# A change to a kernel

A Trainium2 kernel in Tile for eight cores. Each change is traced through the code before it is run; then its result is given, and at the end why.

## The inputs

From the reference program:

~~~python
kernel_name = 'mk_xattn_ffn_d2_seqx_r8_8f30dc'
~~~

The reference program's inputs, by name, type and shape, before any split over the cores:

~~~text
x: bfloat16 [8, 128, 512]
ctx_4096: bfloat16 [8, 128, 512]
mask_Bx1x4096_ff1: bfloat16 [8, 1, 512]
mask_1x1xSxS2_ff0: bfloat16 [1, 1, 128, 128]
L0_xattn_Wq: bfloat16 [64, 128]
L0_xattn_bq: bfloat16 [64]
L0_xattn_Wk: bfloat16 [64, 128]
L0_xattn_bk: bfloat16 [64]
L0_xattn_Wv: bfloat16 [64, 128]
L0_xattn_bv: bfloat16 [64]
L0_xattn_Wo: bfloat16 [128, 64]
L0_xattn_bo: bfloat16 [128]
L0_ffn_w_gate: bfloat16 [1376, 512]
L0_ffn_w_up: bfloat16 [1376, 512]
L0_ffn_w_down: bfloat16 [512, 1376]
L1_xattn_Wq: bfloat16 [4096, 512]
L1_xattn_Wk: bfloat16 [1024, 512]
L1_xattn_Wv: bfloat16 [1024, 512]
L1_xattn_Wo: bfloat16 [512, 4096]
L1_xattn_q_norm_w: bfloat16 [128]
L1_xattn_k_norm_w: bfloat16 [128]
L1_ffn_w12: bfloat16 [1024, 512]
L1_ffn_b12: bfloat16 [1024]
L1_ffn_w3: bfloat16 [512, 512]
L1_ffn_b3: bfloat16 [512]
~~~

## The kernel

This version passes the check below. Parts that the changes do not touch are left out, as marked.

~~~python
import numpy as np
import ml_dtypes
from concourse import mybir
from concourse import bass
from concourse.libnrt import ArmIdentity
from concourse.kernels.custom_comms.operand import get_peer_info
F32 = mybir.dt.float32
BF = mybir.dt.bfloat16
A = mybir.AluOpType
AF = mybir.ActivationFunctionType
X = mybir.AxisListType.X
G = [list(range(8))]
AX = ("core_a", "core_b", "hbm")
EPS = 1e-5
def input_shard_spec():
    return {
        "x": (AX, None, None),
        "ctx_4096": (AX, None, None),
        "mask_Bx1x4096_ff1": (AX, None, None),
        "L0_ffn_w_gate": (AX, None),
        "L0_ffn_w_up": (AX, None),
        "L0_ffn_w_down": (AX, None),
# ... lines 23 to 30 left out
def consts():
    sel = np.zeros((64, 8, 512), dtype=np.float32)
    for h in range(8):
        sel[h, h, :] = -1.0
    return sel.astype(ml_dtypes.bfloat16)
LAT = {("T", "V"): 0.19, ("T", "S"): 0.2, ("V", "T"): 0.08, ("V", "S"): 0.13, ("V", "P"): 0.15, ("S", "V"): 0.15,
# ... lines 37 to 39 left out
CAPS = {"A": 2, "B": 2, "C": 1, "D": 2, "E": 1, "sqq": 3, "big": 2, "nm": 2, "pr": 3, "prT": 3, "rs": 4}
FREE = {"T": 4.4, "S": 4.2, "V": 4.4, "P": 6.7, "M": 10.2}
UNITS = [(0, 0, 2), (0, 2, 2), (0, 4, 4), (1, 0, 4), (1, 4, 4), (2, 0, 4), (2, 4, 4), (3, 0, 4), (3, 4, 2), (3, 6, 2)]
PRIO = {
    'Mb12': 50.3, 'Mb3': -11.15, 'Mb_d': 7.71, 'Mb_g': 76.16, 'Mb_kv': -16.54, 'Mb_o0': -18.66, 'Mb_o1': 10.36, 'Mb_q0': 9.22, 'Mb_q1': -1.73,
    'Mb_u': 26.91, 'Mb_w12': -18.65, 'Mb_w3': 10.37, 'Mw12': 36.91, 'Mw3': -53.31, 'Mwo': -14.14, 'Mwq': -74.64, 'Pb12': 0.0, 'Pb3': 33.04,
    'Pb_d': 17.01, 'Pb_g': -82.13, 'Pb_kv': -21.51, 'Pb_o0': 16.59, 'Pb_o1': 1.7, 'Pb_q0': -16.33, 'Pb_q1': -7.43, 'Pb_u': -17.75, 'Pb_w12':
    9.94, 'Pb_w3': 37.5, 'Pw12': 31.48, 'Pw3': 67.89, 'Pwo': -25.52, 'Pwq': -20.34, 'Sex': -3.89, 'Sge': 30.17, 'Skq': 32.79, 'Sks': 50.87,
    'Skt': -27.58, 'Sr': -12.75, 'Srs': 0.04, 'Ssi': 23.92, 'Stab': 30.86, 'Sx': -31.58, 'Ta': -0.37, 'Tb': -1.7, 'Tc': 0.75, 'Tct': 44.36,
    'Tdn': -2.42, 'Te': -41.2, 'Tf': -13.33, 'Tg': 4.63, 'Tga': -36.15, 'Tht': 74.02, 'Tkm': -17.04, 'Tkq': 26.91, 'Tkt': -28.13, 'Tmt':
    -105.42, 'Tpg': -22.12, 'Tpr': -70.04, 'Tpv': -14.4, 'Tres': 49.69, 'Tsc': -52.69, 'Tup': -1.04, 'Tvm': -30.05, 'Tvp': 8.32, 'Tw2': -19.91,
    'Tw_d': -5.7, 'Tw_g': -8.4, 'Tw_kv': -3.75, 'Tw_o0': 3.9, 'Tw_o1': 30.4, 'Tw_q0': -37.31, 'Tw_q1': 6.82, 'Tw_u': -3.84, 'Tw_w12': -52.31,
    'Tw_w3': 2.99, 'Two': 46.91, 'Vag': -55.55, 'Vbn': -48.42, 'Vc0': -24.33, 'Vc1': 0.32, 'Vd': 3.15, 'Vh': -43.15, 'Vkn': 14.31, 'Vkr': 27.12,
    'Vkt': 20.29, 'Vm': -24.31, 'Vmu': 8.1, 'Vmx': -82.72, 'Vog': -14.02, 'Vot': -47.42, 'Vp': -59.46, 'Vq': -1.95, 'Vqk': -41.15, 'Vqx':
    -17.17, 'ctc': -15.34, 'he': 17.27, 'kx': -26.98, 'mq': 6.2, 'n': 10.23, 'o': 6.68, 'sq': 9.13, 'vev': -7.57, 'vxc': -41.29, 'w2c': 7.61,
# ... lines 55 to 57 left out
PACE, LOOK, TIE = 3.24, 0.06, 0.12
class Job:
    def __init__(self, name, opts, deps, emit, t0, at, like, tag, frees):
        self.name, self.opts, self.deps, self.emit, self.tag, self.frees, self.at = name, opts, deps, emit, tag, frees, at
        self.eng = self.start = self.end = None
        self.dur = min(x for _, x in opts)
        self.asap = max([t0, at] + [d.asap + d.dur + 0.15 for d in deps])
        self.key = (self.asap if like is None else like) + PRIO.get(name, 0.0)
def list_schedule(jobs):
    free = dict(FREE)
    readers, outs, need = {}, {}, {}
    for j in jobs:
        for t in j.frees:
            readers.setdefault(id(t), []).append(j)
        for d in j.deps:
            outs.setdefault(id(d), []).append(j)
        need[id(j)] = len(j.deps)
    slots = {t: [] for t in CAPS}
    ready, order = [j for j in jobs if not j.deps], []
    for j in ready:
        j.avail = [(e, dur, j.at) for e, dur in j.opts]
    while ready:
        cand = []
        for n, j in enumerate(ready):
# ... lines 82 to 88 left out
            for e, dur, t in j.avail:
                st = max(free[e], base, t)
                if best is None or st + dur < best[0] - TIE:
                    best = (st + dur, st, e, dur)
            cand.append((best[1], j.key, n, j, best))
        if not cand:
            raise ValueError("no schedule: " + " ".join(j.name for j in ready))
        lo = min(c[0] for c in cand)
        c = min((c for c in cand if c[0] <= lo + LOOK), key=lambda c: (c[1], c[2]))
        _, st, e, dur = c[4]
        j = c[3]
        j.start, j.end, j.eng = st, st + dur, e
        free[e] = j.end
        if j.tag:
            slots[j.tag].append(j)
        ready.remove(j)
        order.append(j)
        new = list(outs.get(id(j), []))
        while new:
            k = new.pop(0)
            need[id(k)] -= 1
            if k.opts[0][0] == "M":
                k.eng, k.start = "M", max(free["M"], j.end + LAT["P", "M"] + k.at)
                k.end = free["M"] = k.start + k.dur
                order.append(k)
                new += outs.get(id(k), [])
            elif not need[id(k)]:
                k.avail = [(f, dur, max([k.at] + [d.end + (0.0 if k.name == d.name == "Sx" else LAT[(d.eng, f)]) for d in k.deps])) for f, dur in k.opts]
                ready.append(k)
    assert len(order) == len(jobs)
    return order
def plan(L):
    jobs, pt, lnh = [], 0.0657, {}
    def job(name, opts, deps, fn, *a, t0=0.0, at=0.0, like=None, tag=None, frees=()):
        flex = not isinstance(opts, float)
        f = L[fn] if fn else None
        if f is None:
            emit = lambda e: None
        elif flex:
            emit = lambda e: f(*a, e)
        else:
            emit = lambda e: f(*a)
        jobs.append(Job(name, opts if flex else [(name[0], opts)], deps, emit, t0, at, like, tag, frees))
        return jobs[-1]
    jk = job("Tkq", 0.43, [], "st_kq", 1, tag="B", at=4.5)
    jq = job("Tkq", 0.43, [], "st_kq", 0, tag="B", at=4.55)
    jkt = job("Skt", 0.57, [jk], "st_kt", frees=[jk])
    jqx = job("Vqx", 0.66, [jq], "st_qx", frees=[jq])
    jkx = [job("kx", [("V", 0.27), ("S", 0.61)], [jkt], "st_kx", h) for h in range(8)]
    for i in range(9):
        job("Tdu", 0.11, [jq], "st_du", 2, like=5.0)
    wt, we, bc, mv = {}, {}, {}, {}
    def load(n, pd, md, deps, key):
        jb = bc[n] = job("P" + n, pd, deps, "st_ld", n, like=key)
        mv[n] = job("M" + n, md, [jb], None, at=1.1, like=key)
    def send(n, dep, key, sends):
        p = []
        for i, md in enumerate(sends):
            jb = job("Pb_" + n, 0.25, dep + p[-1:], "st_bc", n, i, like=key)
            p.append(jb)
            mv[n, i] = job("Mb_" + n, md, [jb], None, like=key)
            bc[n] = jb
    def bcast_d(gate):
        send("d", [we["d"], gate], 16.0, [4.0])
    def weight(n, td, vd, sd, deps, key, sends, at=0.0, tag="A", after=()):
        wt[n] = job("Tw_" + n, td, deps, "st_wt", n, tag=tag, at=at, like=key)
        we[n] = job("w_" + n, [("V", vd), ("S", sd)], [wt[n]], "st_we", n, frees=[wt[n]], like=key)
        send(n, [we[n], *after], key, sends)
    weight("kv", 0.53, 0.62, 0.9, [], 7.5, [5.8], at=7.6)
    weight("g", 0.53, 0.42, 0.62, [], 8.5, [3.9], at=8.6)
    j2 = job("Tw2", 0.2, [], "st_w2", tag="D", at=8.0)
    j2c = job("w2c", [("V", 0.28), ("S", 0.3)], [j2], "st_w2c", frees=[j2])
    jvp = job("Tvp", 0.4, [j2c], "st_vp", tag="E", at=8.4)
    jvx = job("vxc", [("V", 0.33), ("S", 0.26)], [jvp], "st_vxc", frees=[jvp])
    jr0 = job("Tres", 0.27, [jvx], "st_res", 0, tag="E")
    jr1 = job("Tres", 0.27, [jr0], "st_res", 1, at=10.5)
    weight("u", 0.53, 0.42, 0.62, [], 12.0, [3.9], at=9.0)
    jct = job("Tct", 0.26, [], "st_ct", tag="A", at=8.4, like=12.5)
    jcte = job("ctc", [("V", 0.33), ("S", 0.48)], [jct], "st_ctc", frees=[jct], like=12.6)
    weight("d", 0.75, 0.52, 0.75, [], 14.0, [], at=9.6)
    jex, jpv, jsc, jpr = [], [], [], []
    for p in range(4):
        js = [job("Tsc", 0.25, [jqx] + jkx[4 * hh : 4 * hh + 4], "st_sc", p, hh, tag="B", at=7.0) for hh in range(2)]
        jsc += js
        jm = [job("Vmx", 0.6, [js[hh]], "st_mx", p, hh, frees=[js[hh]]) for hh in range(2)]
        jt = job("Tmt", 0.08, jm, "st_mt", p, tag="A")
        jmq = job("mq", [("S", 0.16), ("V", 0.13)], [jt], "st_mq", p, frees=[jt])
        ex = []
        for hh in range(2):
            jp = job("Tpr", 0.28, [jmq] + jpr[-1:], "st_pr", p, hh, tag="D")
            jpr.append(jp)
            ex.append(job("Sex", 0.48, [jp] + ex, "st_ex", p, hh, tag="big" if hh == 0 else None, frees=[jp]))
        jex += ex
        jpv.append(job("Tpv", 0.2, ex + [jvx] + jpv[-1:], "st_pv", p, tag="C" if p == 0 else None, frees=[ex[0]]))
    tg = job("Stab", 1.28, jex, "st_tab", 0)
    og = [job("Vog", 0.55, [jpv[2]], "st_og", 0), job("Vog", 0.36, [jpv[3]], "st_og", 1, frees=[jpv[0]])]
    ge, pg, ot, wo = [], [], [], []
    for i in range(2):
        ge.append(job("Sge", 0.28 - 0.1 * i, [tg, og[i]], "st_ge", i))
        pg.append(job("Tpg", (3 - 2 * i) * 0.07, [ge[i]] + pg, "st_pg", i, tag="D" if i == 0 else None))
        ot.append(job("Vot", 0.27 - 0.12 * i, [pg[i]], "st_ot", i, at=10.5, frees=[pg[0]] if i else []))
        wo.append(job("Two", (3 - 2 * i) * 0.07, [ot[i], jr1], "st_wo", i))
    te = job("Stab", 1.28, ge, "st_tab", 1)
    def norm(l, deps, tab):
        b = job("Vbn", 0.6, deps, "st_bn", l)
        b = job("Vag", 0.07, [b], "st_ag", l)
        b = job("Srs", 0.19, [b, tab], "st_rs", l, 0)
        rs = job("Srs", 0.09, [b], "st_rs", l, 1)
        o, prev = [], [rs]
        for hf in range(2):
            prev = [job("Vh", 0.45, prev, "st_h", l, hf)]
            lnh[l] = prev[0]
            t = job("Tht", 0.14, prev, "st_ht", l, hf, tag="A")
            o.append(job("he", [("V", 0.2), ("S", 0.26)], [t], "st_he", l, hf, frees=[t]))
        return rs, o
    rs1, h1 = norm("l1", wo, te)
    t1 = h1[1].asap + 0.3
    tk = wo[1].asap
    kn, kms, kmf, ksq, krd = [], [], [], [], []
    for hf in range(2):
        km0 = job("Tkm", 0.54, [mv["kv", 0], jcte] + jsc, "st_km", hf, 0, tag="B", like=tk)
        kms.append(job("Tkm", 0.54, [km0], "st_km", hf, 1, like=tk))
        kmf.append(km0)
        ksq.append(job("Sks", 0.48, [kms[hf]], "st_ks", hf, tag="big", like=tk + 1))
        krd.append(job("Vkr", 0.6, [ksq[hf]], "st_kr", hf, frees=[ksq[hf]], like=tk + 1.5))
    k1 = job("Skq", 0.19, krd + [te], "st_kq2", 0, like=tk + 2)
    k2 = job("Skq", 0.1, [k1], "st_kq2", 1, like=tk + 2)
    for hf in range(2):
        kn.append(job("Vkn", 0.6, [k2, kms[hf], lnh["l1"]], "st_kn", hf, tag="sqq", frees=[kmf[hf]], like=t1 + 1))
    ts = job("Stab", 1.28, [rs1, k2], "st_tab", 2)
    load("wq", 0.1, 1.5, [bc["u"]], 15.0)
    jgd = job("Pgd", 0.1, [jex[3], bc["wq"]], "st_gate", 1, like=16.0)
    bcast_d(jgd)
    weight("q0", 0.53, 0.62, 0.9, [mv["wq"], bc["d"]], tk + 1, [2.92, 2.92])
    load("wo", 0.1, 1.6, [bc["q0"]], tk + 6)
    load("w12", 0.1, 0.4, [bc["wo"]], tk + 6.1)
    load("w3", 0.1, 0.2, [bc["w12"]], tk + 6.2)
    load("b12", 1.0, 0.02, [bc["w3"]], tk + 6.3)
    load("b3", 0.5, 0.02, [bc["b12"]], tk + 6.4)
    mul, sil, last = [], [], []
    for i, n in enumerate((4, 4, 3)):
        b = t1 + 2.1 * i
        jg = job("Tga", 4 * n * pt, h1 + [mv["g", 0]], "st_ga", i, tag="B", t0=b)
        ju = job("Tup", 4 * n * pt, h1 + [mv["u", 0]], "st_up", i, tag="D", t0=b + 1)
        js = job("Ssi", 0.48, [jg, ts], "st_si", i, tag="big", frees=[jg])
        mul.append(job("Vmu", 0.62, [js, ju], "st_mu", i, frees=[js, ju]))
        sil.append(js)
    dn = []
    for t in range(11):
        dn.append(job("Tdn", 4 * pt, [mul[t // 4], mv["d", 0]] + dn[-1:] + wo, "st_dn", t, t0=t1 + 6.3 + 0.26 * t))
    t2 = dn[-1].asap
    jgq = job("Pgd", 0.1, [mul[2], bc["b3"]], "st_gate", None, like=t1 + 5)
    weight("q1", 0.53, 0.62, 0.9, [mv["wq"]], t1 + 2, [2.92, 2.92], after=[jgq])
    te2 = job("Stab", 1.28, sil, "st_tab", 3)
    for hf in range(2):
        v0 = job("Tvm", 0.54, [mv["kv", 0], jcte] + jpv[-1:], "st_vm", hf, 0, tag="C", like=t2)
        v = job("Tvm", 0.54, [v0], "st_vm", hf, 1, like=t2)
        jv = job("vev", [("S", 0.48), ("V", 0.6)], [v], "st_vev", hf, frees=[v0], like=t2 + 1.0)
        last.append(jv)
    jkT = job("Tkt", 0.53, kn, "st_ktt", tag="D", frees=kn, like=t2)
    jkf = job("Vqk", 0.2, [], "st_qkf", like=t1, at=12.0)
    jkTe = job("Vkt", 0.66, [jkT, jkf], "st_kte", frees=[jkT], like=t2 + 1)
    weight("o0", 0.53, 0.62, 0.9, [mv["wo"]], t2, [2.92, 2.92], after=[bc["q1"]])
    weight("o1", 0.53, 0.62, 0.9, [mv["wo"]], t2, [2.92, 2.92], after=[bc["o0"]])
    _, h2 = norm("l2", dn, te2)
    T0 = h2[1].asap + 0.3
    weight("w12", 4 * pt, 0.33, 0.48, [mv["w12"]], T0 + 9, [2.92], tag="C")
    weight("w3", 4 * pt, 0.2, 0.26, [mv["w3"]], T0 + 12, [1.46], tag="C")
    for u, (h, r0, n) in enumerate(UNITS):
        z, b = n / 4, T0 + sum(x[2] for x in UNITS[:u]) / 4 * PACE
        ja0 = job("Ta", 2 * n * pt, h2 + [mv[f"q{h // 2}", h % 2]], "st_a", u, 0, tag="D", t0=b)
        ja = job("Ta", 2 * n * pt, [ja0], "st_a", u, 1)
        jq = job("Vq", [("V", 0.06 + 0.54 * z), ("S", 0.04 + 0.44 * z)], [ja], "st_q", u, frees=[ja0])
        jsq = job("sq", [("P", 0.12 + z), ("S", 0.07 + 0.48 * z)], [jq], "st_sq", u, tag="sqq")
        jb = job("Tb", 0.025 * n, [jsq], "st_b", u, tag="A", frees=[jsq])
        jr0 = job("Sr", 0.15, [jb], "st_r", u, 0, tag="rs", frees=[jb])
        jr = job("Sr", 0.1, [jr0], "st_r", u, 1)
        jc = job("Tc", n * pt, [jq, jkTe], "st_c", u, tag="B")
        jc0 = job("Vc0", 0.132 * n, [jc, jr], "st_c2", u, 0, tag="big")
        jc1 = job("Vc1", 0.132 * n, [jc, jr, jc0], "st_c2", u, 1, frees=[jc, jr0])
        jm = job("Vm", 0.08 + 0.52 * z, [jc1], "st_m", u, tag="nm")
        jx = []
        for i in range(n):
            jx.append(job("Sx", 0.387, [jm] + jx[-1:], "st_x", u, i, tag="pr" if i == 0 else None, frees=[jc0, jm] if i == n - 1 else []))
        jd = job("Vd", 0.09, jx, "st_d", u)
        jn = job("n", [("P", 0.14 + 0.86 * z), ("V", 0.165 * n)], [jd], "st_n", u)
        je = job("Te", n * pt, [jn], "st_e", u, tag="A", frees=[jx[0]])
        jp = job("Vp", [("V", 0.07 + 0.26 * z), ("S", 0.06 + 0.43 * z)], [je], "st_p", u, tag="prT", frees=[je])
        jf = job("Tf", n * pt, [jp] + last, "st_f", u, tag="C", frees=[jp])
        jo = job("o", [("S", 0.04 + 0.44 * z), ("V", 0.06 + 0.54 * z)], [jf], "st_o", u, frees=[jf])
        for i in range(n):
            job("Tg", 4 * pt, [jo, mv[f"o{h // 2}", h % 2]], "st_g", u, i)
    return jobs
def kernel(tc, ins, outs):
    with tc.manual_schedule():
        body(tc, ins, outs)
def body(tc, ins, outs):
    nc = tc.nc
    V, S, P, T, D = nc.vector, nc.scalar, nc.gpsimd, nc.tensor, nc.sync
# ... lines 288 to 293 left out
    ):
        def bank(tag, dt=F32):
            return ps.tile([128, 512 if dt == F32 else 1024], dt, tag=tag, name="ps" + tag,
                           bufs=1 if tag in "CE" else 2)
        def tl(pool, shape, name, dt=BF, tag=None, bufs=None):
            return pool.tile(shape, dt, name=name, **({"tag": tag} if tag else {}), **({"bufs": bufs} if bufs else {}))
# ... lines 300 to 310 left out
        with tc.collective(replica_groups=G, shared_outs=[t[:] for t in shared], sems=16) as cc:
            sems = list(cc.sems)
            def bcast(out, in_, **kw):
                r = sems.pop(0)
                i = cc.remote_dma_broadcast_einops(out, in_, remote_sem=r, **kw)
                cc.wait_inc(r, i, acquire=[out])
            def load(shape, name, src, pool=raw, eng=None, **kw):
                t = tl(pool, shape, name, **kw)
                (eng or D).dma_start(out=t[:], in_=src)
                return t
            S.preload_act_table_set("natural_log_exp_and_others")
            x_b = load([128, 512], "x_b", ins["x"][0])
            wqk = tl(raw, [128, 128], "wqk")
            D.dma_start(out=wqk[0:64, :], in_=ins["L0_xattn_Wq"][:, :])
            D.dma_start(out=wqk[64:128, :], in_=ins["L0_xattn_Wk"][:, :])
            mrow = load([1, 512], "mrow", ins["mask_Bx1x4096_ff1"][0])
            pen = mrow
            bqkb = tl(raw, [64, 2], "bqkb")
            D.dma_start(out=bqkb[:, 1:2], in_=ins["L0_xattn_bk"][:].unsqueeze(1))
            D.dma_start(out=bqkb[:, 0:1], in_=ins["L0_xattn_bq"][:].unsqueeze(1))
            epst = tl(w, [128, 1], "epst", F32)
            ones = tl(w, [128, 128], "ones")
            V.memset(ones[:], 1.0)
            V.memset(epst[:], EPS)
            qext = tl(raw, [128, 512], "qext")
            V.memset(qext[64:128], 0.0)
            for h in range(7):
                V.memset(kext[64:128, h], 0.0)
            ident = tl(w, [128, 128], "ident")
            P.memset(ident[:], 1.0)
            P.affine_select(out=ident[:], in_=ident[:], compare_op=A.is_equal, fill=0.0, base=0, pattern=[[-1, 128]], channel_multiplier=1)
            ident = ident[:]
            P.memset(kext[64:128, 7], 0.0)
            hm = tl(raw, [64, 8], "hm", F32)
            P.memset(hm[:], 1.0)
            P.affine_select(out=hm[:], in_=hm[:], compare_op=A.is_ge, fill=0.0, base=0, pattern=[[-8, 8]], channel_multiplier=1)
            P.affine_select(out=hm[:], in_=hm[:], compare_op=A.is_ge, fill=0.0, base=7, pattern=[[8, 8]], channel_multiplier=-1)
            P.affine_select(out=qext[64:96], in_=qext[64:96], compare_op=A.not_equal, fill=1.0, base=-8, pattern=[[0, 512]], channel_multiplier=1)
            P.dma_start(out=kext[64:72], in_=d_sel[0:8])
# ... lines 350 to 359 left out
            st0 = tl(w, [128, 6], "st0", F32)
            mv0 = tl(w, [128, 2], "mv0", F32)
            V.bn_stats(st0[:], x_b[:])
            V.bn_aggr(mv0[:], st0[:])
            V.tensor_scalar(pen[:], mrow[:], 0.0, -1e9, A.is_le, A.mult)
            D.dma_start(out=kext[72:73], in_=pen[:].unsqueeze(1).broadcast_to([1, 8, 512]))
# ... lines 366 to 378 left out
            D.dma_start(out=qkw_b[:, 1:2], in_=ins["L1_xattn_k_norm_w"][:].unsqueeze(1))
            def evac(out, in_, eng="S"):
                if eng == "V":
                    V.tensor_copy(out, in_)
                else:
                    S.copy(out, in_)
            def rsq(t, scale):
                S.activation(t, t, AF.Ln, bias=epst[:, 0:1], scale=scale)
                return S.activation(t, t, AF.Exp, scale=-0.5)
            def stats(src, name):
                st = tl(w, [128, 6], name + "st", F32)
                mv = tl(w, [128, 2], name + "mv", F32)
                V.bn_stats(st[:], src)
                V.bn_aggr(mv[:], st[:])
                rsq(mv[:, 1:2], 1.0)
                return mv
            def ln_T(src, name, mid=None, eng="V", early=None):
                mv = stats(src, name)
                if early:
                    early()
                h = tl(rot, [128, 512], name + "h", tag="h")
                hT = tl(rot, [128, 512], name + "T", tag="hT")
                for hf in range(2):
                    cs = slice(hf * 256, hf * 256 + 256)
                    V.tensor_scalar(h[:, cs], src[:, cs], mv[:, 0:1], mv[:, 1:2], A.subtract, A.mult)
                if mid:
                    mid()
                for hf in range(2):
                    cs = slice(hf * 256, hf * 256 + 256)
                    pb = bank("A", BF)
                    for k in range(2):
                        c = hf * 256 + k * 128
                        T.transpose(pb[:, k * 128 : k * 128 + 128], h[:, c : c + 128], ident)
                    evac(hT[:, cs], pb[:, 0:256], eng)
                return hT
            def b128(m, k):
                return m[:, k * 128 : k * 128 + 128]
            rsq(mv0[:, 1:2], 1.0)
            h0 = tl(rot, [128, 512], "h0", tag="h")
            V.tensor_scalar(h0[:], x_b[:], mv0[:, 0:1], mv0[:, 1:2], A.subtract, A.mult)
            warm = bank("C")
            def st_du(n):
                T.matmul(warm[:, 0 : n * 128].rearrange("p (a f) -> p a f", a=n), ones[:], ones[:].unsqueeze(1).broadcast_to([128, n, 128]), start=True, stop=True)
            for _ in range(7):
                st_du(4)
            pt0 = bank("D", BF)
            T.transpose(pt0[:, 0:128], wqk[:], ident)
            wT0 = tl(raw, [128, 384], "wT0")
            S.copy(wT0[:, 0:128], pt0[:, 0:128])
            for _ in range(2):
                st_du(4)
            bqk = tl(raw, [64, 2], "bqk", F32)
            V.tensor_copy(bqk[:], bqkb[:])
            mined = tl(w, [128, 11, 64], "mined")
            V.memset(mined[:, 10, :], 0.0)
            raws = {}
            b12_p = tl(raw, [128, 1024], "b12_p")
            b3_p = tl(raw, [128, 512], "b3_p")
            def st_ld(n):
                if n == "wq":
                    raws[n] = tl(raw, [128, 4, 512], n)
                    P.memset(raws[n][0:1, 0, 0:1], 0.0)
                    D.dma_start(out=raws[n][:], in_=ins["L1_xattn_Wq"][:, :].rearrange("(h p) f -> p h f", p=128))
                elif n == "wo":
                    raws[n] = tl(raw, [128, 4, 512], n)
                    P.memset(raws[n][0:1, 0, 0:1], 0.0)
# ... lines 445 to 460 left out
            def st_gate(p):
                P.tensor_copy(scr[0:1, 0:1], aT[0:1, 10, 0:1] if p is None else pTs[p][0:1, 7, 0:1])
            mine = {
                "kv": tl(w, [128, 4, 256], "minekv"),
                "g": tl(w, [128, 4, 172], "mineg"),
                "u": tl(w, [128, 4, 172], "mineu"),
# ... lines 467 to 473 left out
            def st_wt(n):
                pb = wps[n] = bank("C" if n in ("w12", "w3") else "A", BF)
                if n == "kv":
                    src = [(b128(wkv[:, t], k), 128) for k in range(4) for t in range(2)]
                elif n in "gu":
# ... lines 479 to 486 left out
                elif n[0] == "o":
                    src = [(b128(raws["wo"][:, a], int(n[1]) * 2 + h), 128) for h in range(2) for a in range(4)]
                elif n == "w12":
                    src = [(b128(raws["w12"][:], k), 128) for k in range(4)]
# ... lines 491 to 494 left out
            def st_we(n, e):
# ... lines 496 to 505 left out
                else:
                    o = mine[n][:].rearrange("p k f -> p (k f)")
                    evac(o, pb[:, 0 : o.shape[1]], e)
            def st_bc(n, i):
                if n == "kv":
                    bcast(kvT[:], mine[n][:].rearrange("p k f -> p (k f)"), repeat="R p f -> S p R f")
                elif n in "gu":
# ... lines 513 to 527 left out
            def psl(p):
                return slice(p * 128, p * 128 + 128)
            def st_kq(i):
                pkq[i] = bank("B")
                T.matmul(pkq[i][0:64, :], wT0[:, i * 64 : i * 64 + 64], h0[:], start=True, stop=True)
            def st_kt():
                S.activation(kt, pkq[1][0:64, :], AF.Identity, bias=bqk[:, 1:2])
            def st_qx():
                V.tensor_scalar(qext[0:64, :], pkq[0][0:64, :], bqk[:, 0:1], float(1 / np.sqrt(8)), A.add, A.mult)
            def st_kx(h, e):
                if e == "V":
                    V.tensor_scalar(kext[0:64, h, :], kt, hm[:, h : h + 1], None, A.mult)
                else:
                    S.activation(kext[0:64, h, :], kt, AF.Copy, scale=hm[:, h : h + 1])
            def st_sc(p, hh):
                s_ = sb[p, hh] = bank("B")
                T.matmul(s_[:].rearrange("p (h j) -> p h j", h=4), qext[:, psl(p)], kext[:, hh * 4 : hh * 4 + 4, psl(p)], start=True, stop=True)
            def st_mx(p, hh):
                V.tensor_reduce(m0[:, p, hh * 4 : hh * 4 + 4], sb[p, hh][:].rearrange("p (h j) -> p h j", h=4), X, A.max)
            def st_mt(p):
                mts[p] = bank("A", BF)
                T.transpose(mts[p][:, 0:128], m0[:, p, :], ident)
            def st_mq(p, e):
                evac(qext[64:72, psl(p)], mts[p][0:8, 0:128], e)
            def st_pr(p, hh):
                stp[p, hh] = bank("D")
                for h4 in range(4):
                    T.matmul(stp[p, hh][:, h4 * 128 : h4 * 128 + 128], kext[:, hh * 4 + h4, psl(p)], qext[:, psl(p)], start=True, stop=True)
            def st_ex(p, hh):
                if hh == 0:
                    pTs[p] = tl(rot, [128, 8, 128], "pT", tag="big")
                S.activation(pTs[p][:, hh * 4 : hh * 4 + 4, :], stp[p, hh][:].rearrange("p (h j) -> p h j", h=4), AF.Exp)
            def st_pv(p):
                if p == 0:
                    box["pvo"] = bank("C")
                for h in range(8):
                    c0 = (p * 8 + h) * 9
                    T.matmul(box["pvo"][:, c0 : c0 + 9], pTs[p][:, h, :], vx[:, p, h, :], start=True, stop=True)
            def st_w2():
                pb = box["w2"] = bank("D", BF)
                T.transpose(pb[:, 0:64], wv0[:], ident[0:64, 0:64])
                T.transpose(pb[0:64, 128:256], wo0[:], ident)
            def st_w2c(e):
                evac(wT0[:, 128:192], box["w2"][:, 0:64], e)
                evac(wT0[0:64, 256:384], box["w2"][0:64, 128:256], e)
            def st_vp():
                pb = box["vp"] = bank("E")
                T.matmul(pb[:, 0:256].rearrange("p (a f) -> p a f", a=4), ones[:], bv_p[:].unsqueeze(1).broadcast_to([128, 4, 64]), start=True, stop=False)
                for p in range(4):
                    T.matmul(pb[:, p * 64 : p * 64 + 64], ctx[:, psl(p)], wT0[:, 128:192], start=False, stop=(p == 3))
            def st_vxc(e):
                evac(vx[:, :, :, 0:8], box["vp"][:, 0:256].rearrange("p (a h d) -> p a h d", a=4, h=8), e)
            def st_res(i):
                if i == 0:
                    box["resid"] = bank("E")
                    T.matmul(box["resid"][:], ident, x_b[:], start=True, stop=True, skip_group_check=True)
                else:
                    T.matmul(box["resid"][:], bo_p[:], maskbc[:], start=False, stop=True, skip_group_check=True)
            ctxT = tl(w, [128, 512], "ctxT")
            def st_ct():
                box["ct"] = bank("A", BF)
                for k in range(4):
                    T.transpose(box["ct"][:, k * 128 : k * 128 + 128], b128(ctx[:], k), ident)
            def st_ctc(e):
                evac(ctxT[:], box["ct"][:, 0:512], e)
            TABS = [lambda: S.preload_act_table(AF.Gelu), lambda: S.preload_act_table_set("natural_log_exp_and_others"),
                    lambda: S.preload_act_table(AF.Silu), lambda: S.preload_act_table_set("natural_log_exp_and_others")]
            def st_tab(i):
                TABS[i]()
            og = tl(raw, [128, 4, 8, 8], "og", F32)
            rl = tl(raw, [128, 4, 8, 1], "rl", F32)
            ogl = tl(raw, [128, 256], "ogl")
            oT = tl(raw, [64, 512], "oT")
            def st_og(i):
                pvo4 = box["pvo"][:, 0:288].rearrange("p (a h c) -> p a h c", a=4, c=9)
                if i == 0:
                    V.reciprocal(rl[:, 0:3], pvo4[:, 0:3, :, 8:9])
                    V.tensor_mul(og[:, 0:3], pvo4[:, 0:3, :, 0:8], rl[:, 0:3].broadcast_to([128, 3, 8, 8]))
                else:
                    V.reciprocal(rl[:, 3], pvo4[:, 3, :, 8:9])
                    V.tensor_mul(og[:, 3], pvo4[:, 3, :, 0:8], rl[:, 3].broadcast_to([128, 8, 8]))
            def st_ge(i):
                ps_ = slice(0, 3) if i == 0 else slice(3, 4)
                S.activation(ogl[:, ps_.start * 64 : ps_.stop * 64], og[:, ps_].rearrange("p a h d -> p (a h d)"), AF.Gelu)
            def st_pg(i):
                if i == 0:
                    box["pg"] = bank("D", BF)
                for p in ((0, 1, 2), (3,))[i]:
                    T.transpose(box["pg"][0:64, psl(p)], ogl[:, p * 64 : p * 64 + 64], ident)
            def st_ot(i):
                cs = slice(0, 384) if i == 0 else slice(384, 512)
                V.tensor_mul(oT[:, cs], box["pg"][0:64, cs], maskbc[0:64, cs])
            def st_wo(i):
                cs = slice(0, 384) if i == 0 else slice(384, 512)
                T.matmul(box["resid"][:, cs], wT0[0:64, 256:384], oT[:, cs], start=False, stop=True, skip_group_check=True)
            lst, lmv, lh, lhT, lpb = {}, {}, {}, {}, {}
            def st_bn(l):
                lst[l] = tl(w, [128, 6], l + "st", F32)
                V.bn_stats(lst[l][:], box["resid"][:])
            def st_ag(l):
                lmv[l] = tl(w, [128, 2], l + "mv", F32)
                V.bn_aggr(lmv[l][:], lst[l][:])
            def st_rs(l, i):
                t = lmv[l][:, 1:2]
                if i == 0:
                    S.activation(t, t, AF.Ln, bias=epst[:, 0:1], scale=1.0)
                else:
                    S.activation(t, t, AF.Exp, scale=-0.5)
            def st_h(l, hf):
                if hf == 0:
                    lh[l] = tl(rot, [128, 512], l + "h", tag="h")
                cs = slice(hf * 256, hf * 256 + 256)
                V.tensor_scalar(lh[l][:, cs], box["resid"][:, cs], lmv[l][:, 0:1], lmv[l][:, 1:2], A.subtract, A.mult)
            def st_ht(l, hf):
                lpb[l, hf] = bank("A", BF)
                for k in range(2):
                    T.transpose(lpb[l, hf][:, k * 128 : k * 128 + 128], b128(lh[l][:], hf * 2 + k), ident)
            def st_he(l, hf, e):
                if hf == 0:
                    lhT[l] = tl(rot, [128, 512], l + "T", tag="hT")
                evac(lhT[l][:, hf * 256 : hf * 256 + 256], lpb[l, hf][:, 0:256], e)
            kvT5 = kvT[:].rearrange("p r (k t f) -> p r k t f", k=4, t=2)
            v1 = tl(w, [128, 8, 128], "v1")
            kT = tl(w, [128, 8, 128], "kT")
            ss = tl(w, [128, 8], "ssk", F32)
            qkf = tl(w, [128, 1], "qkf", F32)
            qkw = tl(w, [128, 2], "qkw", F32)
            kps, vps, sqk, kn = {}, {}, {}, {}
            def kv_mm(pk_, t, hf, kk):
                for k in (2 * kk, 2 * kk + 1):
                    T.matmul(pk_[:].rearrange("p (r f) -> p r f", r=4), ctxT[:, k * 128 : k * 128 + 128], kvT5[:, hf * 4 : hf * 4 + 4, k, t, :], start=(k == 0), stop=(k == 3))
            def st_km(hf, kk):
                if kk == 0:
                    kps[hf] = bank("B")
                kv_mm(kps[hf], 0, hf, kk)
            def st_ks(hf):
                sqk[hf] = tl(rot, [128, 4, 128], "sqk", F32, tag="big")
                S.activation(sqk[hf][:], kps[hf][:].rearrange("p (r f) -> p r f", r=4), AF.Square)
            def st_kr(hf):
                V.tensor_reduce(ss[:, hf * 4 : hf * 4 + 4], sqk[hf][:], X, A.add)
            def st_kq2(i):
                if i == 0:
                    S.activation(ss[:], ss[:], AF.Ln, bias=epst[:, 0:1], scale=1.0 / 128)
                else:
                    S.activation(ss[:], ss[:], AF.Exp, scale=-0.5)
            def st_kn(hf):
                kn[hf] = tl(rot, [128, 4, 128], "kn", tag="sqq", bufs=3)
                V.tensor_mul(kn[hf][:], kps[hf][:].rearrange("p (r f) -> p r f", r=4), ss[:, hf * 4 : hf * 4 + 4].unsqueeze(2).broadcast_to([128, 4, 128]))
            def st_ktt():
                box["kT"] = bank("D", BF)
                for q in range(8):
                    T.transpose(box["kT"][:, q * 128 : q * 128 + 128], kn[q // 4][:, q % 4], ident)
            def st_qkf():
                V.tensor_copy(qkw[:], qkw_b[:])
                V.scalar_tensor_tensor(qkf[:], qkw[:, 0:1], float(1 / np.sqrt(128)), qkw[:, 1:2], A.mult, A.mult)
            def st_kte():
                V.tensor_scalar(kT[:].rearrange("p b f -> p (b f)"), box["kT"][:], qkf[:, 0:1], None, A.mult)
            def st_vm(hf, kk):
                if kk == 0:
                    vps[hf] = bank("C")
                kv_mm(vps[hf], 1, hf, kk)
            def st_vev(hf, e):
                evac(v1[:, hf * 4 : hf * 4 + 4].rearrange("p r f -> p (r f)"), vps[hf][:], e)
# ... lines 691 to 695 left out
            def gu(tag, wt, i):
                pp = bank(tag)
                for t in range(4 if i < 2 else 3):
                    c = (i * 4 + t) * 128
                    n = min(128, 1376 - c)
                    for k in range(4):
                        T.matmul(pp[0:n, t * 128 : t * 128 + 128], wt[:, k, c : c + n], lhT["l1"][:, k * 128 : k * 128 + 128], start=(k == 0), stop=(k == 3))
                pgu[tag, i] = pp
            def st_ga(i):
                gu("B", gTf, i)
            def st_up(i):
                gu("D", uTf, i)
            def spans(i):
                return [(128, 0, 4)] if i < 2 else [(128, 0, 2), (96, 2, 3)]
            def st_si(i):
                sgs[i] = tl(rot, [128, 512], "sg", F32, tag="big")
                for n, a, b in spans(i):
                    S.activation(sgs[i][0:n, a * 128 : b * 128], pgu["B", i][0:n, a * 128 : b * 128], AF.Silu)
            def st_mu(i):
                for n, a, b in spans(i):
                    V.tensor_mul(aT[0:n, i * 4 + a : i * 4 + b].rearrange("p t f -> p (t f)"), sgs[i][0:n, a * 128 : b * 128], pgu["D", i][0:n, a * 128 : b * 128])
            def st_dn(t):
                n = min(128, 1376 - t * 128)
                T.matmul(box["resid"][:], aT[0:n, t], dTf[0:n, t], start=False, stop=True, skip_group_check=True)
# ... lines 720 to 723 left out
            def uu(u):
                h, r0, n = units[u]
                return h, r0, n, h * 8 + r0
            def st_a(u, lo):
                h, r0, n, g = uu(u)
                if lo == 0:
                    pqs[u] = bank("D")
                pq = pqs[u]
                wv = wqT[h][:].rearrange("p r (k f) -> p r k f", k=4)
                for i in range(lo * (n // 2), (lo + 1) * (n // 2)):
                    for k in range(4):
                        T.matmul(pq[:, i * 128 : i * 128 + 128], wv[:, r0 + i, k, :], lhT["l2"][:, k * 128 : k * 128 + 128], start=(k == 0), stop=(k == 3))
            def st_q(u, e):
                h, r0, n, g = uu(u)
                evac(qT[:, g : g + n].rearrange("p a f -> p (a f)"), pqs[u][:, 0 : n * 128], e)
            def st_sq(u, e):
                h, r0, n, g = uu(u)
                sq = tl(rot, [128, 4, 128], "sqq", tag="sqq", bufs=3)
                if e == "S":
                    S.activation(sq[:, 0:n], qT[:, g : g + n], AF.Square)
                else:
                    P.tensor_mul(sq[:, 0:n], qT[:, g : g + n], qT[:, g : g + n])
                sqs[u] = sq
            def st_b(u):
                h, r0, n, g = uu(u)
                psss[u] = bank("A")
                for i in range(n):
                    T.matmul(psss[u][:, i : i + 1], sqs[u][:, i], ones[:, 0:1], start=True, stop=True)
            def st_r(u, hf):
                h, r0, n, g = uu(u)
                if hf == 0:
                    rst[u] = tl(rot, [128, 4], "rs_", F32, tag="rs", bufs=4)
                    S.activation(rst[u][:, 0:n], psss[u][:, 0:n], AF.Ln, bias=epst[:, 0:1], scale=1.0 / 128)
                else:
                    S.activation(rst[u][:, 0:n], rst[u][:, 0:n], AF.Exp, scale=-0.5)
            def st_c(u):
                h, r0, n, g = uu(u)
                s_ = bank("B")
                for i in range(n):
                    T.matmul(s_[:, i * 128 : i * 128 + 128], qT[:, g + i], kT[:, r0 + i], start=True, stop=True)
                sps[u] = s_
            def st_c2(u, lo):
                h, r0, n, g = uu(u)
                if lo == 0:
                    lgs[u] = tl(rot, [128, 4, 128], "lg", F32, tag="big")
                for i in range(lo * (n // 2), (lo + 1) * (n // 2)):
                    V.scalar_tensor_tensor(lgs[u][:, i], sps[u][:, i * 128 : i * 128 + 128], rst[u][:, i : i + 1], m1[:], A.mult, A.add)
            def st_m(u):
                h, r0, n, g = uu(u)
                nm = tl(rot, [128, 4], "nm", F32, tag="nm")
                V.tensor_reduce(nm[:, 0:n], lgs[u][:, 0:n], X, A.max, negate=True)
                nms[u] = nm
            def st_x(u, i):
                h, r0, n, g = uu(u)
                lg, nm = lgs[u], nms[u]
                if i == 0:
                    prs[u] = (tl(rot, [128, 4, 128], "pr", tag="pr", bufs=3), tl(rot, [128, 4], "ls", F32, tag="ls", bufs=3))
                pr, ls = prs[u]
                S.activation(pr[:, i], lg[:, i], AF.Exp, bias=nm[:, i : i + 1], accum_out=ls[:, i : i + 1])
            def st_d(u):
                h, r0, n, g = uu(u)
                V.reciprocal(prs[u][1][:, 0:n], prs[u][1][:, 0:n])
            def st_n(u, e):
                h, r0, n, g = uu(u)
                pr, ls = prs[u]
                if e == "V":
                    for i in range(n):
                        V.tensor_scalar(pr[:, i], pr[:, i], ls[:, i : i + 1], None, A.mult)
                else:
                    P.tensor_mul(pr[:, 0:n], pr[:, 0:n], ls[:, 0:n].unsqueeze(2).broadcast_to([128, n, 128]))
            def st_e(u):
                h, r0, n, g = uu(u)
                pbs[u] = bank("A", BF)
                for i in range(n):
                    T.transpose(pbs[u][:, i * 128 : i * 128 + 128], prs[u][0][:, i], ident)
            def st_p(u, e):
                h, r0, n, g = uu(u)
                prTs[u] = tl(rot, [128, 4, 128], "prT", tag="prT", bufs=3)
                evac(prTs[u][:, 0:n].rearrange("p a f -> p (a f)"), pbs[u][:, 0 : n * 128], e)
            def st_f(u):
                h, r0, n, g = uu(u)
                pos[u] = bank("C")
                for i in range(n):
                    T.matmul(pos[u][:, i * 128 : i * 128 + 128], v1[:, r0 + i], prTs[u][:, i], start=True, stop=True)
            def st_o(u, e):
                h, r0, n, g = uu(u)
                evac(oT1[:, g : g + n].rearrange("p a f -> p (a f)"), pos[u][:, 0 : n * 128], e)
            def st_g(u, i):
                h, r0, n, g = uu(u)
                T.matmul(box["resid"][:], oT1[:, g + i], woT[h][:, r0 + i], start=False, stop=True, skip_group_check=True)
# ... lines 814 to 826 left out
            T.matmul(resid[:], ones[:], b3_p[:], start=False, stop=True, skip_group_check=True)
            S.preload_act_table(AF.Silu)
            x4 = tl(rot, [128, 4, 128], "x4", tag="pr", bufs=3)
            s1 = tl(rot, [128, 512], "s1", F32, tag="big")
# ... lines 831 to 840 left out
            for hf in range(2):
                cs = slice(hf * 256, hf * 256 + 256)
                for m in range(4):
                    T.matmul(resid[:, cs], x4[:, m], w3f[:, m, cs], start=False, stop=True, skip_group_check=True)
                ress.append(tl(rot, [128, 512], f"res{hf}", tag="hT")[:, 0:256])
                V.tensor_copy(ress[hf], resid[:, cs])
            rx = [sems.pop(0) for _ in range(2)]
# ... lines 848 to 861 left out
~~~

## The check

Each version is built for the chip and then run in the instruction-level simulator with its race detector on. The run must end, and the outputs must be finite and agree with the reference within bounds. A version can fail by a data race, a semaphore race, a deadlock, NaN or inf, wrong values, a read of memory that it has not written, or a refusal by the build. The simulator fills memory that was never written with NaN and refuses most reads of bytes that still belong to an earlier tile. Tile gives a tile its slot at its first write; tiles of one tag take their slots in the order in which the code first writes them, while other ready work may be reordered; a deadlock over slots is found when the kernel is built.

## Change 1, to the kernel above

~~~diff
--- before.py
+++ after.py
@@ -136,7 +136,7 @@
     jqx = job("Vqx", 0.66, [jq], "st_qx", frees=[jq])
     jkx = [job("kx", [("V", 0.27), ("S", 0.61)], [jkt], "st_kx", h) for h in range(8)]
     for i in range(9):
-        job("Tdu", 0.11, [jq], "st_du", 2, like=5.0)
+        job("Tdu", 0.12, [jq], "st_du", 2, like=5.0)
     wt, we, bc, mv = {}, {}, {}, {}
     def load(n, pd, md, deps, key):
         jb = bc[n] = job("P" + n, pd, deps, "st_ld", n, like=key)
@@ -154,18 +154,18 @@
         wt[n] = job("Tw_" + n, td, deps, "st_wt", n, tag=tag, at=at, like=key)
         we[n] = job("w_" + n, [("V", vd), ("S", sd)], [wt[n]], "st_we", n, frees=[wt[n]], like=key)
         send(n, [we[n], *after], key, sends)
-    weight("kv", 0.53, 0.62, 0.9, [], 7.5, [5.8], at=7.6)
-    weight("g", 0.53, 0.42, 0.62, [], 8.5, [3.9], at=8.6)
+    weight("kv", 0.4, 0.62, 0.9, [], 7.5, [5.8], at=7.6)
+    weight("g", 0.4, 0.42, 0.62, [], 8.5, [3.9], at=8.6)
     j2 = job("Tw2", 0.2, [], "st_w2", tag="D", at=8.0)
     j2c = job("w2c", [("V", 0.28), ("S", 0.3)], [j2], "st_w2c", frees=[j2])
     jvp = job("Tvp", 0.4, [j2c], "st_vp", tag="E", at=8.4)
     jvx = job("vxc", [("V", 0.33), ("S", 0.26)], [jvp], "st_vxc", frees=[jvp])
     jr0 = job("Tres", 0.27, [jvx], "st_res", 0, tag="E")
     jr1 = job("Tres", 0.27, [jr0], "st_res", 1, at=10.5)
-    weight("u", 0.53, 0.42, 0.62, [], 12.0, [3.9], at=9.0)
-    jct = job("Tct", 0.26, [], "st_ct", tag="A", at=8.4, like=12.5)
+    weight("u", 0.36, 0.42, 0.62, [], 12.0, [3.9], at=9.0)
+    jct = job("Tct", 0.2, [], "st_ct", tag="A", at=8.4, like=12.5)
     jcte = job("ctc", [("V", 0.33), ("S", 0.48)], [jct], "st_ctc", frees=[jct], like=12.6)
-    weight("d", 0.75, 0.52, 0.75, [], 14.0, [], at=9.6)
+    weight("d", 0.42, 0.52, 0.75, [], 14.0, [], at=9.6)
     jex, jpv, jsc, jpr = [], [], [], []
     for p in range(4):
         js = [job("Tsc", 0.25, [jqx] + jkx[4 * hh : 4 * hh + 4], "st_sc", p, hh, tag="B", at=7.0) for hh in range(2)]
@@ -175,7 +175,7 @@
         jmq = job("mq", [("S", 0.16), ("V", 0.13)], [jt], "st_mq", p, frees=[jt])
         ex = []
         for hh in range(2):
-            jp = job("Tpr", 0.28, [jmq] + jpr[-1:], "st_pr", p, hh, tag="D")
+            jp = job("Tpr", 0.27, [jmq] + jpr[-1:], "st_pr", p, hh, tag="D")
             jpr.append(jp)
             ex.append(job("Sex", 0.48, [jp] + ex, "st_ex", p, hh, tag="big" if hh == 0 else None, frees=[jp]))
         jex += ex
@@ -188,12 +188,10 @@
         pg.append(job("Tpg", (3 - 2 * i) * 0.07, [ge[i]] + pg, "st_pg", i, tag="D" if i == 0 else None))
         ot.append(job("Vot", 0.27 - 0.12 * i, [pg[i]], "st_ot", i, at=10.5, frees=[pg[0]] if i else []))
         wo.append(job("Two", (3 - 2 * i) * 0.07, [ot[i], jr1], "st_wo", i))
-    te = job("Stab", 1.28, ge, "st_tab", 1)
-    def norm(l, deps, tab):
+    def norm(l, deps):
         b = job("Vbn", 0.6, deps, "st_bn", l)
         b = job("Vag", 0.07, [b], "st_ag", l)
-        b = job("Srs", 0.19, [b, tab], "st_rs", l, 0)
-        rs = job("Srs", 0.09, [b], "st_rs", l, 1)
+        rs = job("Prs", 0.15, [b], "st_rs", l)
         o, prev = [], [rs]
         for hf in range(2):
             prev = [job("Vh", 0.45, prev, "st_h", l, hf)]
@@ -201,21 +199,20 @@
             t = job("Tht", 0.14, prev, "st_ht", l, hf, tag="A")
             o.append(job("he", [("V", 0.2), ("S", 0.26)], [t], "st_he", l, hf, frees=[t]))
         return rs, o
-    rs1, h1 = norm("l1", wo, te)
+    rs1, h1 = norm("l1", wo)
     t1 = h1[1].asap + 0.3
     tk = wo[1].asap
-    kn, kms, kmf, ksq, krd = [], [], [], [], []
+    kn, kms, kmf, ksq, krd, k2 = [], [], [], [], [], []
     for hf in range(2):
         km0 = job("Tkm", 0.54, [mv["kv", 0], jcte] + jsc, "st_km", hf, 0, tag="B", like=tk)
         kms.append(job("Tkm", 0.54, [km0], "st_km", hf, 1, like=tk))
         kmf.append(km0)
         ksq.append(job("Sks", 0.48, [kms[hf]], "st_ks", hf, tag="big", like=tk + 1))
         krd.append(job("Vkr", 0.6, [ksq[hf]], "st_kr", hf, frees=[ksq[hf]], like=tk + 1.5))
-    k1 = job("Skq", 0.19, krd + [te], "st_kq2", 0, like=tk + 2)
-    k2 = job("Skq", 0.1, [k1], "st_kq2", 1, like=tk + 2)
+        k2.append(job("Pkq", 0.2, [krd[hf]], "st_kq2", hf, like=tk + 2))
     for hf in range(2):
-        kn.append(job("Vkn", 0.6, [k2, kms[hf], lnh["l1"]], "st_kn", hf, tag="sqq", frees=[kmf[hf]], like=t1 + 1))
-    ts = job("Stab", 1.28, [rs1, k2], "st_tab", 2)
+        kn.append(job("Vkn", 0.6, [k2[hf], kms[hf], lnh["l1"]], "st_kn", hf, tag="sqq", frees=[kmf[hf]], like=t1 + 1))
+    ts = job("Stab", 1.28, ge, "st_tab", 1)
     load("wq", 0.1, 1.5, [bc["u"]], 15.0)
     jgd = job("Pgd", 0.1, [jex[3], bc["wq"]], "st_gate", 1, like=16.0)
     bcast_d(jgd)
@@ -239,7 +236,7 @@
     t2 = dn[-1].asap
     jgq = job("Pgd", 0.1, [mul[2], bc["b3"]], "st_gate", None, like=t1 + 5)
     weight("q1", 0.53, 0.62, 0.9, [mv["wq"]], t1 + 2, [2.92, 2.92], after=[jgq])
-    te2 = job("Stab", 1.28, sil, "st_tab", 3)
+    te2 = job("Stab", 1.28, sil, "st_tab", 2)
     for hf in range(2):
         v0 = job("Tvm", 0.54, [mv["kv", 0], jcte] + jpv[-1:], "st_vm", hf, 0, tag="C", like=t2)
         v = job("Tvm", 0.54, [v0], "st_vm", hf, 1, like=t2)
@@ -250,7 +247,7 @@
     jkTe = job("Vkt", 0.66, [jkT, jkf], "st_kte", frees=[jkT], like=t2 + 1)
     weight("o0", 0.53, 0.62, 0.9, [mv["wo"]], t2, [2.92, 2.92], after=[bc["q1"]])
     weight("o1", 0.53, 0.62, 0.9, [mv["wo"]], t2, [2.92, 2.92], after=[bc["o0"]])
-    _, h2 = norm("l2", dn, te2)
+    _, h2 = norm("l2", dn)
     T0 = h2[1].asap + 0.3
     weight("w12", 4 * pt, 0.33, 0.48, [mv["w12"]], T0 + 9, [2.92], tag="C")
     weight("w3", 4 * pt, 0.2, 0.26, [mv["w3"]], T0 + 12, [1.46], tag="C")
@@ -261,8 +258,8 @@
         jq = job("Vq", [("V", 0.06 + 0.54 * z), ("S", 0.04 + 0.44 * z)], [ja], "st_q", u, frees=[ja0])
         jsq = job("sq", [("P", 0.12 + z), ("S", 0.07 + 0.48 * z)], [jq], "st_sq", u, tag="sqq")
         jb = job("Tb", 0.025 * n, [jsq], "st_b", u, tag="A", frees=[jsq])
-        jr0 = job("Sr", 0.15, [jb], "st_r", u, 0, tag="rs", frees=[jb])
-        jr = job("Sr", 0.1, [jr0], "st_r", u, 1)
+        jr0 = job("Sr", 0.15, [jb, te2], "st_r", u, 0, tag="rs", frees=[jb])
+        jr = job("Sr", 0.1, [jr0, te2], "st_r", u, 1)
         jc = job("Tc", n * pt, [jq, jkTe], "st_c", u, tag="B")
         jc0 = job("Vc0", 0.132 * n, [jc, jr], "st_c2", u, 0, tag="big")
         jc1 = job("Vc1", 0.132 * n, [jc, jr, jc0], "st_c2", u, 1, frees=[jc, jr0])
@@ -390,7 +387,7 @@
                 mv = tl(w, [128, 2], name + "mv", F32)
                 V.bn_stats(st[:], src)
                 V.bn_aggr(mv[:], st[:])
-                rsq(mv[:, 1:2], 1.0)
+                P.tensor_scalar(mv[:, 1:2], mv[:, 1:2], EPS, -0.5, A.add, A.pow)
                 return mv
             def ln_T(src, name, mid=None, eng="V", early=None):
                 mv = stats(src, name)
@@ -413,7 +410,7 @@
                 return hT
             def b128(m, k):
                 return m[:, k * 128 : k * 128 + 128]
-            rsq(mv0[:, 1:2], 1.0)
+            P.tensor_scalar(mv0[:, 1:2], mv0[:, 1:2], EPS, -0.5, A.add, A.pow)
             h0 = tl(rot, [128, 512], "h0", tag="h")
             V.tensor_scalar(h0[:], x_b[:], mv0[:, 0:1], mv0[:, 1:2], A.subtract, A.mult)
             warm = bank("C")
@@ -425,8 +422,8 @@
             T.transpose(pt0[:, 0:128], wqk[:], ident)
             wT0 = tl(raw, [128, 384], "wT0")
             S.copy(wT0[:, 0:128], pt0[:, 0:128])
-            for _ in range(2):
-                st_du(4)
+            st_du(4)
+            st_du(2)
             bqk = tl(raw, [64, 2], "bqk", F32)
             V.tensor_copy(bqk[:], bqkb[:])
             mined = tl(w, [128, 11, 64], "mined")
@@ -590,7 +587,7 @@
                     T.transpose(box["ct"][:, k * 128 : k * 128 + 128], b128(ctx[:], k), ident)
             def st_ctc(e):
                 evac(ctxT[:], box["ct"][:, 0:512], e)
-            TABS = [lambda: S.preload_act_table(AF.Gelu), lambda: S.preload_act_table_set("natural_log_exp_and_others"),
+            TABS = [lambda: S.preload_act_table(AF.Gelu),
                     lambda: S.preload_act_table(AF.Silu), lambda: S.preload_act_table_set("natural_log_exp_and_others")]
             def st_tab(i):
                 TABS[i]()
@@ -627,12 +624,9 @@
             def st_ag(l):
                 lmv[l] = tl(w, [128, 2], l + "mv", F32)
                 V.bn_aggr(lmv[l][:], lst[l][:])
-            def st_rs(l, i):
+            def st_rs(l):
                 t = lmv[l][:, 1:2]
-                if i == 0:
-                    S.activation(t, t, AF.Ln, bias=epst[:, 0:1], scale=1.0)
-                else:
-                    S.activation(t, t, AF.Exp, scale=-0.5)
+                P.tensor_scalar(t, t, EPS, -0.5, A.add, A.pow)
             def st_h(l, hf):
                 if hf == 0:
                     lh[l] = tl(rot, [128, 512], l + "h", tag="h")
@@ -662,14 +656,12 @@
                 kv_mm(kps[hf], 0, hf, kk)
             def st_ks(hf):
                 sqk[hf] = tl(rot, [128, 4, 128], "sqk", F32, tag="big")
-                S.activation(sqk[hf][:], kps[hf][:].rearrange("p (r f) -> p r f", r=4), AF.Square)
+                S.activation(sqk[hf][:], kps[hf][:].rearrange("p (r f) -> p r f", r=4), AF.Square, scale=float(1 / np.sqrt(128)))
             def st_kr(hf):
                 V.tensor_reduce(ss[:, hf * 4 : hf * 4 + 4], sqk[hf][:], X, A.add)
-            def st_kq2(i):
-                if i == 0:
-                    S.activation(ss[:], ss[:], AF.Ln, bias=epst[:, 0:1], scale=1.0 / 128)
-                else:
-                    S.activation(ss[:], ss[:], AF.Exp, scale=-0.5)
+            def st_kq2(hf):
+                t = ss[:, hf * 4 : hf * 4 + 4]
+                P.tensor_scalar(t, t, EPS, -0.5, A.add, A.pow)
             def st_kn(hf):
                 kn[hf] = tl(rot, [128, 4, 128], "kn", tag="sqq", bufs=3)
                 V.tensor_mul(kn[hf][:], kps[hf][:].rearrange("p (r f) -> p r f", r=4), ss[:, hf * 4 : hf * 4 + 4].unsqueeze(2).broadcast_to([128, 4, 128]))
~~~

### Trace

1. Hunks in order.
 - Tdu: estimate 0.11 to 0.12; emits `st_du` on PSUM tile `warm`, bank C.
 - Weights kv, g, u, d and Tct: shorter estimates only; tag A.
 - Tpr: 0.28 to 0.27; tag D.
 - `te` removed. `norm` loses `tab`; two Srs jobs become one `Prs` on `lmv[l]`.
 - k1/k2 become two `Pkq` jobs, one per half of `ss`; `kn` depends on `k2[hf]`; `ts` depends on `ge` with index 1.
 - `te2` uses index 2; `norm("l2", dn)`.
 - `Sr` jobs gain `te2` as a dependency.
 - `stats` and the `mv0` line: `rsq` replaced by `P.tensor_scalar(..., EPS, -0.5, A.add, A.pow)`.
 - Warm-up: `st_du(4)` twice becomes `st_du(4)`, `st_du(2)`.
 - `TABS` goes from four entries to three.
 - `st_rs`, `st_ks`, `st_kq2` bodies follow the new forms.

2. Tdu and bank C. `bank("C")` has one slot, held by `warm` until its last `st_du`. Could a Tdu land after `st_pv(0)`, so that `pvo` waits for a release queued behind it on T? T is free at 4.4. Tkq runs at 4.5 to 4.93, the other 4.93 to 5.36. Tdu then becomes ready; nine at 0.12 take 1.08, so the last starts near 6.3 and ends near 6.5, plus a small latency. Other first T jobs carry `at=7.0` (Tsc), 7.6, 8.0, 8.4 and later. The scheduler takes candidates within `lo + LOOK`, 0.06, so none of these overtakes. Tpv needs `ex`, which follows Tsc. All Tdu precede Tpv, whatever the priority. `at=7.0` closes it.

3. The short warm matmul. `warm[:, 0 : n * 128].rearrange(..., a=n)` with n=2 is [128,2,128], and the moving operand broadcasts to [128,2,128]. That is 256 fp32 columns, half of a 2 KiB bank, with `start=True`. The shapes agree, and the nine jobs already use n=2.

4. Estimates. The durations only feed `list_schedule`. Emission order can change, but every job is emitted after its `deps`, and tagged jobs are limited by `CAPS`. Part of that function is left out, so the exact order is not derivable. Can a greedy choice strand a slot? B: two `kps` tiles are held until Vkn; Vkn needs Pkq and `lnh["l1"]`, and that chain needs A, D and P but no new B. The km jobs depend on all `jsc`, so no score tile waits behind them. Tga then gets B. "big": `sqk` is freed by Vkr, which needs only Sks. "sqq": two `kn` slots of three are freed by Tkt. D: Tup is freed by Vmu, which needs Ssi and `ts`, now dependent on `ge` alone. Removing `te` and k1 shortens these chains. No cycle appears.

5. The new engine choice. `opts if flex else [(name[0], opts)]` gives "P" for Prs and Pkq. `FREE` has P. Vag to Prs and Vkr to Pkq need `LAT[("V","P")]`, which is printed. Prs to Vh and Pkq to Vkn need `LAT[("P","V")]`. The printed head of `LAT` does not show that pair, and the rest of the table is left out; it is not decided by printed lines and remains a small open risk of a KeyError during the build.

6. Calls and names. `st_rs(l)` is called through `job("Prs", 0.15, [b], "st_rs", l)`, one argument. `st_kq2(hf)` receives `hf`. `f(*a)` passes no engine for non-flexible jobs. `te` has no remaining printed use in `plan`: k1 is gone and the `norm("l1", ...)` call drops it. `te2` is assigned before the UNITS loop. `k2` is a list initialised with the others. `PRIO.get(name, 0.0)` tolerates new names. Arguments match.

7. The pow instruction. Operands are `lmv[l][:, 1:2]`, `mv0[:, 1:2]`, `mv[:, 1:2]` in `stats` and `ss` halves, all fp32 SBUF from pool `w`. Does GpSimd touch PSUM? The Trainium skill's PSUM page forbids it; none of these is PSUM. Immediates match the two-op form already used on V. Op0 add EPS, op1 power -0.5 gives (var+EPS)^-0.5, the same value as exp(-0.5 ln(var+EPS)). The Trainium skill does not list ops accepted for pow, so its legality rests on the ALU enumeration and is not refuted by any printed line.

8. The k norm value. Before: ln(sum/128 + EPS), then exp of -0.5 times it. Now `AF.Square` with `scale=1/sqrt(128)`: (x/sqrt 128)^2 sums to sum/128. The skill's ScalarE page gives func(scale*in+bias), so the scale acts inside the square, as needed. Then +EPS and power -0.5: equal. hf=0 covers `ss[:, 0:4]`, hf=1 covers `ss[:, 4:8]`; `st_kn(hf)` reads the same half.

9. Ordering of `ss`. Vkr(0) writes 0:4, Pkq(0) updates it in place, Vkn(0) reads it; likewise for 4:8. Could Pkq(0) run beside Vkr(1)? The bytes are disjoint, and if tracking is coarser it only adds a wait on something emitted earlier. Deps put Pkq(hf) after Vkr(hf) and before Vkn(hf) in emission, so the tracker sees each read-after-write and semaphores follow. Here the Pool instructions on `ss` keep each partition on the same Q7 core.

10. Norm order. Vag writes `lmv[l]` columns 0:2, Prs rewrites column 1, and Vh reads 0:1 and 1:2 after it through `prev = [rs]`. In the head, `V.bn_aggr(mv0)` precedes the P line, and `V.tensor_scalar(h0...)` follows it. The writers exist under the same names.

11. Activation tables. Sequence: initial ln/exp set; Sex; tg = index 0 Gelu after all `jex`; Sge; ts = index 1 Silu after `ge`; Ssi after `ts`; te2 = index 2 ln/exp after every `sil`. Does anything need Ln or Exp between Gelu and te2? Srs and Skq did and are gone. Sr could now precede te2, so both Sr jobs take it as a dependency; Sx follows Sr through jc1 and Vm. Square and Copy also run there; the skill says cheap functions are filler in every set. Index 3 is no longer called.

12. The Pool queue. Pb jobs, loads and gates share P with Prs and Pkq. Could a Prs wait on a broadcast queued behind it? Prs waits on Vag, whose transitive inputs are emitted earlier; M entries enter `order` after their P job and before users. Every wait points backwards in one order common to all cores, so no cycle forms. The bodies of `st_bc` and `st_ld` are partly left out. The number of broadcasts, hence `sems.pop(0)` calls, does not change.

13. Weighing. The riskiest new access is Pool's in-place update of `ss` halves, closed by the `[krd[hf]]` and `k2[hf]` dependencies with tracked tiles. The Exp/Ln table question is closed by `te2` on `Sr`. Left over are the unseen `("P","V")` entry and the greedy order, neither of which shows a fault. The forecast is that the version should pass.

Verdict before the run: it passes the check (chance of passing: 80 in 100).

### Result

The version was refused by the build.

~~~text
AssertionError: tensor_scalar on nc.gpsimd: op0=add and op1=pow must each be one of bypass, add, subtract, mult, max, min, is_equal, is_gt, is_ge, is_le, is_lt, the Pool engine's TENSOR_SCALAR op set (neuron-cc: NCC_IXCG966 "Instruction engine check failed (Pool)"; a bit-vector op pair is a Vector-engine-only form there, NCC_IBIR766). not_equal and the bit-vector ops run on nc.vector.tensor_scalar; divide, pow, mod and abs_max on neither engine's tensor_scalar
~~~

## Trying a fix

Step 7 left open whether `A.pow` was legal, and that is the fault: the assertion rejects `op0=add` and `op1=pow` on `nc.gpsimd` and says `pow` is on neither engine's `tensor_scalar`. Four printed lines have it: `mv0`, `stats`, `st_rs` and `st_kq2`. A repair that keeps this change's aim needs (v+EPS)^-0.5 without a table function. Halving steps with `V.reciprocal`, then a last reciprocal, supply it; the two jobs move to V.

~~~diff
--- before.py
+++ after.py
@@ -192,5 +192,5 @@
         b = job("Vbn", 0.6, deps, "st_bn", l)
         b = job("Vag", 0.07, [b], "st_ag", l)
-        rs = job("Prs", 0.15, [b], "st_rs", l)
+        rs = job("Vrs", 0.15, [b], "st_rs", l)
         o, prev = [], [rs]
         for hf in range(2):
@@ -210,5 +210,5 @@
         ksq.append(job("Sks", 0.48, [kms[hf]], "st_ks", hf, tag="big", like=tk + 1))
         krd.append(job("Vkr", 0.6, [ksq[hf]], "st_kr", hf, frees=[ksq[hf]], like=tk + 1.5))
-        k2.append(job("Pkq", 0.2, [krd[hf]], "st_kq2", hf, like=tk + 2))
+        k2.append(job("Vkq", 0.2, [krd[hf]], "st_kq2", hf, like=tk + 2))
     for hf in range(2):
         kn.append(job("Vkn", 0.6, [k2[hf], kms[hf], lnh["l1"]], "st_kn", hf, tag="sqq", frees=[kmf[hf]], like=t1 + 1))
@@ -383,4 +383,15 @@
                 S.activation(t, t, AF.Ln, bias=epst[:, 0:1], scale=scale)
                 return S.activation(t, t, AF.Exp, scale=-0.5)
+            rtmp = tl(w, [128, 8], "rtmp", F32)
+            def rsv(t):
+                n = t.shape[1]
+                s, r = rtmp[:, 0:n], rtmp[:, 4 : 4 + n]
+                V.tensor_scalar(t, t, EPS, 0.5, A.add, A.mult)
+                V.tensor_scalar(s, t, 1.0, 0.5, A.mult, A.add)
+                for _ in range(10):
+                    V.reciprocal(r, s)
+                    V.tensor_mul(r, r, t)
+                    V.scalar_tensor_tensor(s, s, 0.5, r, A.mult, A.add)
+                V.reciprocal(t, s)
             def stats(src, name):
                 st = tl(w, [128, 6], name + "st", F32)
@@ -388,5 +399,5 @@
                 V.bn_stats(st[:], src)
                 V.bn_aggr(mv[:], st[:])
-                P.tensor_scalar(mv[:, 1:2], mv[:, 1:2], EPS, -0.5, A.add, A.pow)
+                rsv(mv[:, 1:2])
                 return mv
             def ln_T(src, name, mid=None, eng="V", early=None):
@@ -411,5 +422,5 @@
             def b128(m, k):
                 return m[:, k * 128 : k * 128 + 128]
-            P.tensor_scalar(mv0[:, 1:2], mv0[:, 1:2], EPS, -0.5, A.add, A.pow)
+            rsv(mv0[:, 1:2])
             h0 = tl(rot, [128, 512], "h0", tag="h")
             V.tensor_scalar(h0[:], x_b[:], mv0[:, 0:1], mv0[:, 1:2], A.subtract, A.mult)
@@ -626,6 +637,5 @@
                 V.bn_aggr(lmv[l][:], lst[l][:])
             def st_rs(l):
-                t = lmv[l][:, 1:2]
-                P.tensor_scalar(t, t, EPS, -0.5, A.add, A.pow)
+                rsv(lmv[l][:, 1:2])
             def st_h(l, hf):
                 if hf == 0:
@@ -661,6 +671,5 @@
                 V.tensor_reduce(ss[:, hf * 4 : hf * 4 + 4], sqk[hf][:], X, A.add)
             def st_kq2(hf):
-                t = ss[:, hf * 4 : hf * 4 + 4]
-                P.tensor_scalar(t, t, EPS, -0.5, A.add, A.pow)
+                rsv(ss[:, hf * 4 : hf * 4 + 4])
             def st_kn(hf):
                 kn[hf] = tl(rot, [128, 4, 128], "kn", tag="sqq", bufs=3)
~~~

No `pow` remains at the printed places. Starting from root 1, eleven averaging steps in all reach the root even for v near EPS, where about eight halvings come first, and likewise up to about 1e5. `LAT[("P", "V")]` is no longer needed by these jobs. New risks are 32 bytes per partition for `rtmp`, a changed list order on V that could strand a slot, and a further fault that the refusal hid. Chance of passing: 77 in 100.

The patched version passed the check.

The run confirms that the check accepts the averaging form; the patched version was not run on a chip. The patch cures the fault: no refused op pair is left and ScalarE stays out of these reciprocal roots. It gives up Pool for them. Each `rsv` call emits 33 V instructions, while the jobs keep the estimates 0.15 and 0.2, which are worth mending.

## Why change 1 failed

An ALU op is legal only where the instruction and the engine that carry it accept it. The build's assertion holds that set for `tensor_scalar` on Pool, and it closes the same form to V as well, so changing the engine alone would not have helped. Before the change these lines were protected because the inverse root ran as `AF.Ln` followed by `AF.Exp` on ScalarE, with no power op anywhere in the printed kernel.

On a chip. The build refuses this version, so no program exists and nothing reaches a chip.

The trace in hindsight. Step 7 went wrong. It asked about PSUM, then wrote "Immediates match the two-op form already used on V" and that legality "rests on the ALU enumeration and is not refuted by any printed line". The first is true of the argument form but does not settle which ops are accepted; the second was assumed: an op that exists in `mybir.AluOpType` is not thereby accepted by every instruction on every engine, and the V form, `A.is_le, A.mult`, says nothing of pow on Pool. The printed kernel had no pow, a sign that the op was new and its legality unproved. The step closed on the absence of a rule.

Step 13 went wrong as well: it called the in-place update of `ss` the riskiest new access and left over only the `("P","V")` entry and the greedy order, so the open question of step 7 dropped out of the weighing.

Step 5's risk is not answered by the runs: the patched version names the jobs `Vrs` and `Vkq`, so their results no longer cross from P to V. Steps 8 and 11 do not bear on the refusal.

To carry over. When a change brings an ALU op to an instruction or an engine that did not carry it before, check each op against the set which that instruction accepts on that engine. The message puts `pow` on neither Pool's nor Vector's `tensor_scalar`; an op's presence in the ALU enumeration does not show it.
